# A change to a kernel

A Trainium2 kernel in raw Bass. Each change is traced through the code before it is run; then its result is given, and at the end why.

## The inputs

The reference program's inputs, by name, type and shape:

~~~text
x: float32 [3125, 256]
src: int32 [50000]
dst: int32 [50000]
L0_gnn_W1_l: float32 [256, 256]
L0_gnn_W1_r: float32 [256, 256]
L0_gnn_b1: float32 [256]
L0_gnn_W2_l: float32 [256, 256]
L0_gnn_W2_r: float32 [256, 256]
L0_gnn_b2: float32 [256]
L0_ffn_router_w: float32 [8, 256]
L0_ffn_w1: float32 [8, 256, 256]
L0_ffn_b1: float32 [8, 256]
L0_ffn_w2: float32 [8, 256, 256]
L0_ffn_b2: float32 [8, 256]
~~~

## The kernel

This version passes the check below. Parts that the changes do not touch are left out, as marked.

~~~python
from contextlib import ExitStack
import concourse.bass as bass
from concourse import mybir
F32 = mybir.dt.float32
F16 = mybir.dt.float16
I32 = mybir.dt.int32
U32 = mybir.dt.uint32
ALU = mybir.AluOpType
ACT = mybir.ActivationFunctionType
AX = mybir.AxisListType
RMAX = bass.bass_isa.ReduceOp.max
P = 128
EPS = 1e-5
EXPONENT_AT = 23
def build(nc, x, src, dst, w1l, w1r, b1, w2l, w2r, b2, router_w, ew1, eb1, ew2, eb2, out):
    N, D = x.shape
    E = src.shape[0]
    KD = D // P
    NT = -(-N // P)
    LAST = N - (NT - 1) * P
    WD = 4
    KEYS = NT * WD
    GW = 8
    HALF = 4
    TILE_GROUPS = P // (GW * WD)
    NW = -(-N // (GW * WD)) * GW
    NGROUP = NW // GW
    WPP = 112
    NG = NW // WPP
    PARTS = ((0, 4), (4, NG))
    RUN = 125
    FIRSTS = 4
    CHUNK = FIRSTS * RUN
    NCH = E // CHUNK
    ALL_COLS = 400
    ALL_ROWS = E // ALL_COLS
    AC = NT * P
    NE = router_w.shape[0]
    TOPK = 2
    BATCH = 4
    FIRST_OF = (0, 4, 8, 12, 16, 20, 23)
    NB = len(FIRST_OF)
    IN_BATCH = [b - a for a, b in zip(FIRST_OF, FIRST_OF[1:] + (NT,))]
    KEPT = 2 * BATCH
    LAST_AT = (NB - 1) * BATCH + IN_BATCH[-1] - 1
    SUMS = 4
    REGION = N + P + (-(N + P)) % 16
    MAX_TILES = (TOPK * N) // P + NE
    MIN_TILES = (TOPK * N) // P
    XW = D + 8
    COEF, CHOSEN, NODE_ID = D, D + TOPK, D + 2 * TOPK
    ACC_ROWS = (NT + 1) * P
    ACC_PARTS = 5
    assert N % ACC_PARTS == 0
    MIN_PAIRS = (TOPK * N) // P // 2
    NTAB = MAX_TILES + 6
    assert NCH <= P and NCH * CHUNK == E and ALL_ROWS <= P and ALL_ROWS * ALL_COLS == E
    assert max(IN_BATCH) <= BATCH and FIRST_OF[-1] + BATCH <= NB * BATCH
    assert NW == NG * WPP and N <= NW * WD <= AC and KEYS <= P and GW == 2 * HALF and HALF * P == 512
    with ExitStack() as ctx:
        def sb(name, shape, dt):
            return ctx.enter_context(nc.sbuf_tensor(name, shape, dt))
        def sem(name):
            return ctx.enter_context(nc.semaphore(name))
        bank = [ctx.enter_context(nc.psum_tensor(f"bank{i}", [P, 512], F32)) for i in range(4, 8)]
        counts_ps = ctx.enter_context(nc.psum_tensor("counts_ps", [P, 4, 512], F32))
        z1_dram = nc.dram_tensor("z1_dram", (NT * P, D), F32, kind="Internal").ap()
        z2_dram = nc.dram_tensor("z2_dram", (NT * P, D), F32, kind="Internal").ap()
        y2_dram = nc.dram_tensor("y2_dram", (NT * P, 2 * D), F16, kind="Internal").ap()
        acc_dram = nc.dram_tensor("acc_dram", (ACC_ROWS, D), F32, kind="Internal").ap()
        xs_dram = nc.dram_tensor("xs_dram", (NE * REGION + P, XW), F32, kind="Internal").ap()
# ... lines 72 to 106 left out
        STEP = 4
        STEPS = ALL_COLS // STEP
# ... lines 109 to 113 left out
        def early(shape, dt, parts=P):
            n = 1 if dt is F16 else 2
            for d in shape:
                n *= d
            a = adj_flat[0:parts, used[0]:used[0] + n].bitcast(dt)
            used[0] += n + n % 2
            assert used[0] <= NT * AC - AC
            return a.rearrange("p (a b) -> p a b", b=shape[1]) if len(shape) == 2 else a
# ... lines 122 to 153 left out
        def later(shape, dt, flat=onehots, used=oh_used):
            n = 1
            for d in shape:
                n *= d
            a = flat[:, used[0]:used[0] + 2 * n].bitcast(dt)
            used[0] += 2 * n
            if len(shape) == 2:
                a = a.rearrange("p (a b) -> p a b", b=shape[1])
            if len(shape) == 3:
                a = a.rearrange("p (a b c) -> p a b c", b=shape[1], c=shape[2])
            return a
        def later_h(shape):
            n = shape[0] if len(shape) == 1 else shape[0] * shape[1]
            a = onehots[:, oh_used[0]:oh_used[0] + n]
            oh_used[0] += n + n % 2
            return a if len(shape) == 1 else a.rearrange("p (a b) -> p a b", b=shape[1])
        tok = ([w_flat[:, k * XW:(k + 1) * XW] for k in range(2 * KD - 1)] + [lo_t[:, 0:2 * XW].bitcast(F32)]
               + [later([XW], F32) for _ in range(KEPT - 2 * KD)])
        pad_t = biases[:, 0:XW]
# ... lines 173 to 188 left out
        before = later_h([BATCH + 1, NE])
# ... lines 190 to 199 left out
        FREE_TILES = 2 * KD * D // P
        ew1_sb, ew2_sb, eb_sb = (adj[:, n * NE:(n + 1) * NE, 0:2 * KD * D].bitcast(F32) for n in range(3))
        assert 3 * NE <= NT and KD == 2
        def ew(of, e, k):
            return of[:, bass.ds(e, 1), k * D:(k + 1) * D].rearrange("p a n -> p (a n)")
        moe_used = [2 * KD * D]
        def expert(shape, dt):
            n = 2
            for d in shape:
                n *= d
            if moe_used[0] % AC == 0:
                moe_used[0] += 2 * KD * D
            if moe_used[0] // AC != (moe_used[0] + n - 1) // AC:
                moe_used[0] = (moe_used[0] // AC + 1) * AC + 2 * KD * D
            assert moe_used[0] % AC + n <= AC
            return later(shape, dt, adj_flat, moe_used)
        xe = [expert([XW], F32) for _ in range(2)]
        xe_t = [expert([D], F32) for _ in range(2)]
        hb = [expert([D], F32) for _ in range(2)]
        ge = [expert([D], F32) for _ in range(2)]
        ge_t = [expert([D], F32) for _ in range(2)]
        ye = [expert([D], F32) for _ in range(2)]
        ysum = [expert([D], F32) for _ in range(2)]
        ids = [expert([1], U32) for _ in range(2)]
        cof = [expert([1], F32) for _ in range(2)]
        match = [expert([TOPK], F32) for _ in range(2)]
        row_meta = expert([NTAB, XW - D], F32)
        cnt = expert([NE], F32)
        end_i = expert([NE], I32)
        nt_i = expert([NE], I32)
# ... lines 230 to 237 left out
        tab_ef = expert([NTAB], F32)
        tab_ei = expert([NTAB // 2], I32)
        tab_fi = expert([NTAB], I32)
        tab_ri = expert([NTAB], I32)
        npair_i = expert([2], I32)
        names = ["edges_in", "x_in", "w_in", "consts", "iota", "first_ge", "firsts", "chunk_ix", "start_ix",
# ... lines 244 to 247 left out
                 "masks", "prefix", "slots", "flag_out", "all_in", "all_free", "all_keys", "all_onehot",
                 "all_counted", "all_window", "all_kept", "all_done", "deg_eq", "deg_counted", "all_degrees",
                 "held", "pool_held", "pool_step", "z1_in", "table", "ends", "padded", "zeros", "meta_in",
                 "ew_in", "xe_tr", "xe_t_in", "hid", "hb_in", "ge_in", "ge_tr", "ge_t_in", "ye_ps", "ye_in", "ye_taken",
                 "added", "out_done"]
        S = {n: sem(n) for n in names}
        NQ = 5
        y2_in = [sem(f"y2_in{c}") for c in range(NQ)]
        chain = sem("dve_chain")
        chunk_in = [sem(f"chunk_in{q}") for q in range(2)]
        run_in = [sem(f"run_in{q}") for q in range(2)]
        scattered = [sem(f"scattered{q}") for q in range(2)]
        xe_in = [sem(f"xe_in{h}") for h in range(2)]
        ye_out = [sem(f"ye_out{h}") for h in range(2)]
        block = ctx.enter_context(nc.Block())
        runs_src = src[0:E].rearrange("(p c) -> p c", c=RUN)
        runs_dst = dst[0:E].rearrange("(p c) -> p c", c=RUN)
        chunks = dst.rearrange("(p c) -> p c", c=CHUNK)
        runs_of_dst = dst.rearrange("(p c) -> p c", c=RUN)
        def tile_rows(ap, t):
            return ap[bass.ds(t * P, P), :]
        def pad_experts(engine, of):
            engine.wait_ge(S["ends"], 1)
            engine.wait_ge(S["zeros"], 1)
            for e in of:
                end = engine.value_load(end_i[0:1, e:e + 1], min_val=e * REGION, max_val=e * REGION + N)
                engine.dma_start(xs_dram[bass.ds(end, P), :], pad_t).then_inc(S["padded"], 16)
        def copy_out(engine, parts):
            engine.wait_ge(S["added"], 1)
            for c in parts:
                at = slice(c * (N // ACC_PARTS), (c + 1) * (N // ACC_PARTS))
                engine.dma_start(out[at, :], acc_dram[at, :]).then_inc(S["out_done"], 16)
        @block.sync
        def _(sp):
# ... lines 282 to 334 left out
            def node_tile(t):
                sp.wait_ge(S["zx_taken"], t + 1)
                sp.dma_start(zi[:, :], tile_rows(z2_dram, t + 1)).then_inc(S["z_in"], 16)
                sp.dma_start(xt[:, :], tile_rows(x, t + 1)).then_inc(S["x_in"], 16)
                sp.wait_ge(S["u_ready"], t + 1)
                sp.dma_start(tile_rows(acc_dram, t), uo).then_inc(S["u_out"], 16)
            with sp.Fori(0, FREE_TILES) as t:
                node_tile(t)
            with sp.Fori(0, NE) as e:
                node_tile(e + FREE_TILES)
                sp.wait_ge(S["agg"], NT + FREE_TILES)
                for to, w_e in ((ew1_sb, ew1), (ew2_sb, ew2)):
                    sp.dma_start(to[:, bass.ds(e, 1), :].rearrange("p a (k n) -> p (a k) n", n=D),
                                 w_e[bass.ds(e, 1), :, :].rearrange("a (k p) n -> p (a k) n", p=P)
                                 ).then_inc(S["ew_in"], 16)
                for n, b_e in enumerate((eb1, eb2)):
                    sp.dma_start(ew(eb_sb, e, n), b_e[bass.ds(e, 1), :].to_broadcast((P, D))).then_inc(S["ew_in"], 16)
            with sp.Fori(FREE_TILES + NE, NT - 2) as t:
                node_tile(t)
# ... lines 354 to 356 left out
            for t in range(NT - 2, NT):
                sp.wait_ge(S["u_ready"], t + 1)
                sp.dma_start(acc_dram[t * P:(t + 1) * P, :], uo).then_inc(S["u_out"], 16)
            pad_experts(sp, range(0, NE // 2))
            sp.wait_ge(S["table"], 1)
            pairs = sp.value_load(npair_i[0:1, 0:1], min_val=MIN_PAIRS, max_val=(MAX_TILES + 1) // 2)
            def rows_of_pair(i):
                return [sp.value_load(tab_ri[0:1, bass.ds(i * 2 + h, 1)], min_val=0, max_val=NE * REGION)
                        for h in range(2)]
            def load_pair(i, rows_at=None):
                for h, row in enumerate(rows_at or rows_of_pair(i)):
                    sp.dma_start(xe[h], xs_dram[bass.ds(row, P), :]).then_inc(xe_in[h], 16)
            first_rows = rows_of_pair(0)
            sp.wait_ge(S["padded"], 16 * NE)
            sp.wait_ge(ye_out[1], 16)
            for q in range(2):
                sp.wait_ge(scattered[q], 16 * TOPK * len(range(q, NT, 2)))
            load_pair(0, first_rows)
            sp.wait_ge(S["xe_tr"], 1)
            sp.wait_ge(S["meta_in"], 2)
            load_pair(1)
            with sp.Fori(0, pairs) as i:
                sp.wait_ge(S["xe_tr"], i + 2)
                sp.wait_ge(S["meta_in"], i * 2 + 4)
                load_pair(i + 2)
            copy_out(sp, range(0, 3))
            sp.wait_ge(S["out_done"], 16 * ACC_PARTS)
        @block.gpsimd
        def _(pool):
            g = nc.gpsimd
            g.iota(wstart, [[WD, NW]], base=0, channel_multiplier=0).then_inc(S["iota"], 1)
            g.iota(wlo_i, [[WD * WPP, NG]], base=0, channel_multiplier=WD).then_inc(S["iota"], 1)
            g.iota(iota_4[:, :, :], [[1, P], [0, HALF]], base=1, channel_multiplier=0,
                   allow_small_or_imprecise_dtypes=True).then_inc(S["iota"], 1)
            pool.wait_ge(S["consts"], 1)
            g.affine_select(out=ident[:, :], in_=ident[:, :], compare_op=ALU.not_equal, fill=1.0, base=0,
                            pattern=[[-1, P]], channel_multiplier=1).then_inc(S["iota"], 1)
            pool.wait_ge(S["chunk_ix"], 1)
            for part, (lo, hi) in enumerate(PARTS):
                for k in range(lo, hi):
# ... lines 397 to 399 left out
            for part, (lo, hi) in enumerate(PARTS):
                pool.wait_ge(S["start_ix"], part + 1)
                for k in range(lo, hi):
                    for r, v in ((run_d, runs_dst), (run_s, runs_src)):
                        g.indirect_dma_start(r[:, k, :], None, v,
                                             bass.IndirectOffsetOnAxis(ap=start_u[:, k:k + 1], axis=1)
                                             ).then_inc(run_in[part], 16)
            pool.wait_ge(S["flag_in"], len(PARTS))
            g.partition_all_reduce(flag_all[:, :], flag[:, :], P, RMAX).then_inc(S["flag_all"], 1)
            with pool.Fori(0, NT) as t:
# ... lines 410 to 412 left out
                g.tensor_tensor(stat[:, 13:14], stat[:, 8:9], stat[:, 12:13], ALU.mult).then_inc(S["rstd_in"], 1)
            pool.wait_ge(S["agg"], 1)
            g.iota(iota_ei, [[1, NE]], base=0, channel_multiplier=0).then_inc(S["iota"], 1)
            g.iota(iota_j, [[1, NTAB]], base=0, channel_multiplier=0).then_inc(S["iota"], 1)
            pool.wait_ge(S["tri_in"], 1)
            g.affine_select(out=node[:, LAST_AT:LAST_AT + 1], in_=node[:, LAST_AT:LAST_AT + 1], compare_op=ALU.is_ge, fill=0.0,
                            base=LAST - 1, pattern=[[0, 1]], channel_multiplier=-1).then_inc(S["iota"], 1)
            g.iota(meta[:, :, NODE_ID - D:NODE_ID - D + 1], [[P, NB * BATCH], [0, 1]], base=0, channel_multiplier=1,
                   allow_small_or_imprecise_dtypes=True).then_inc(S["iota"], 1)
            g.affine_select(out=tri, in_=tri, compare_op=ALU.is_gt, fill=0.0, base=0,
                            pattern=[[1, P]], channel_multiplier=-1).then_inc(S["iota"], 1)
            def root(t):
                pool.wait_ge(S["var_in"], t + NT + 1)
                g.tensor_tensor(stat[:, 8:9], stat[:, 9:10], stat[:, 10:11], ALU.pow).then_inc(S["rstd_in"], 1)
            def scatter(t, j, rows=P):
                pool.wait_ge(S["slots"], j + 1)
                pool.sem_inc(S["pool_held"], 1)
                for k in range(TOPK):
                    g.indirect_dma_start(xs_dram, bass.IndirectOffsetOnAxis(
                        ap=slots[0:rows, t * TOPK + k:t * TOPK + k + 1], axis=0),
                        tok[t % KEPT][0:rows, :], None).then_inc(scattered[t % 2], 16)
                if t > 0:
                    pool.wait_ge(scattered[(t - 1) % 2], ((t - 1) // 2 + 1) * (16 * TOPK))
                    pool.sem_inc(S["tok_free"], 1)
            pool.wait_ge(S["zeros"], 1)
            pool.dma_start(acc_dram[NT * P:, :], pad_t[:, 0:D]).then_inc(ye_out[0], 16)
            pool.dma_start(xs_dram[NE * REGION:, :], pad_t).then_inc(ye_out[1], 16)
            pool.sem_inc(S["tok_free"], KEPT)
            to_scatter = [(t0 + q, j) for j, t0 in enumerate(FIRST_OF) for q in range(IN_BATCH[j])]
            for t in range(NT):
# ... lines 443 to 445 left out
            for t, j in to_scatter[NT - BATCH - 1:]:
                scatter(t, j, LAST if t == NT - 1 else P)
            pool.wait_ge(S["table"], 1)
            pool.wait_ge(S["u_out"], 16 * NT)
            pairs = pool.value_load(npair_i[0:1, 0:1], min_val=MIN_PAIRS, max_val=(MAX_TILES + 1) // 2)
            with pool.Fori(0, pairs) as i:
                for h in range(2):
                    first = pool.value_load(tab_fi[0:1, bass.ds(i * 2 + h, 1)], min_val=0, max_val=MAX_TILES)
                    pool.wait_ge(ye_out[0], (first + 1) // 2 * 16 + 16)
                    pool.wait_ge(ye_out[1], first // 2 * 16 + 16)
                    pool.wait_ge(S["ye_in"], i * 2 + h + 3)
                    pool.sem_inc(S["pool_held"], 1)
                    g.indirect_dma_start(acc_dram, bass.IndirectOffsetOnAxis(ap=ids[h], axis=0), ye[h], None,
                                         compute_op=ALU.add).then_inc(ye_out[h], 16)
            for h in range(2):
                pool.wait_ge(ye_out[h], pairs * 16 + 16)
            pool.sem_inc(S["added"], 1)
        def group_onehots(dve, group, slot):
            dve.wait_ge(S["counted"], group - 1)
            group_onehots_now(group, slot)
        def group_onehots_now(group, slot):
            for oh, n, of in ((oh_src, P, lo_t), (oh_key, KEYS, key_t)):
                last = nc.vector.tensor_tensor(
                    oh[0:RUN, slot, :].rearrange("p (g k w) -> p g k w", g=2, w=HALF),
                    iota_4[0:RUN, 0:n, :].rearrange("p (g k) w -> p g k w", g=1).to_broadcast((RUN, 2, n, HALF)),
                    of[0:RUN, bass.ds(group * GW, GW)].rearrange("p (g a w) -> p g a w", g=2, a=1
                                                                 ).to_broadcast((RUN, 2, n, HALF)), ALU.is_equal)
            last.then_inc(S["onehot"], 1)
        def group_counts(pe, group, slot):
            pe.wait_ge(S["onehot"], group + 1)
            for g in range(2):
                stat_g = oh_src[0:RUN, slot, g * HALF * P:(g + 1) * HALF * P].rearrange("p (k w) -> p k w", w=HALF)
                mov_g = oh_key[0:RUN, slot, g * HALF * KEYS:(g + 1) * HALF * KEYS].rearrange("p (k w) -> p k w", w=HALF)
                for h in range(HALF):
                    last = nc.tensor.matmul(counts_ps[:, 2 * slot + g, h * P:h * P + KEYS],
                                            stat_g[:, :, h:h + 1].rearrange("p k a -> p (k a)"),
                                            mov_g[:, :, h:h + 1].rearrange("p k a -> p (k a)"), start=True, stop=True)
            last.then_inc(S["counted"], 1)
        def group_keep(act, group, slot):
            act.wait_ge(S["counted"], group + 1)
            nc.scalar.activation(
                adj[:, :, bass.ds(group * GW * WD, GW * WD)].rearrange("p b (h d) -> p b h d", d=WD),
                counts_ps[:, 2 * slot:2 * slot + 2, :].rearrange("p g (w c) -> p (g w) c", w=HALF)[:, :, 0:KEYS]
                .rearrange("p h (b d) -> p b h d", d=WD),
                ACT.Copy).then_inc(S["adj_in"], 1)
        @block.vector
        def _(dve):
# ... lines 493 to 495 left out
            def link(ins):
                count[0] += 1
                ins.then_inc(chain, 1)
                dve.wait_ge(chain, base[0] + count[0])
# ... lines 500 to 577 left out
            def stats(t):
                dve.wait_ge(S["x_in"], 16 * (t + 1))
                link(v.bn_stats(stat[:, 0:6], xt[:, :]))
                dve.sem_inc(S["held"], 1)
                link(v.bn_aggr(stat[:, 6:8], stat[:, 0:6]))
                v.tensor_scalar(stat[:, 12:13], stat[:, 6:7], -1.0, None, ALU.mult)
                v.tensor_scalar(stat[:, 9:10], stat[:, 7:8], EPS, None, ALU.add).then_inc(S["var_in"], 1)
            def split_y(t, out_, scale, bias=None):
                dve.wait_ge(S["hi_in"], t + 1)
                last = v.scalar_tensor_tensor(out_[0], bank[1][:, 0:D], scale, out_[1], ALU.mult, ALU.subtract)
                if bias is not None:
                    last = v.tensor_tensor(zt[:, :], bank[1][:, D:2 * D], bias, ALU.add)
                last.then_inc(S["yz_in"], 1)
            def yrow(t):
                return (y[:, bass.ds(t, 1), 0:D].rearrange("p a n -> p (a n)"),
                        y[:, bass.ds(t, 1), D:2 * D].rearrange("p a n -> p (a n)"))
# ... lines 594 to 597 left out
            def phase1(t, first=False, groups=TILE_GROUPS):
                stats(t)
                for q in range(groups):
                    group = t * TILE_GROUPS + q
                    if first and q < 2:
                        group_onehots_now(group, q % 2)
                    else:
                        group_onehots(dve, group, q % 2)
                    if q == min(2, groups - 1) and not first:
                        split_y(t - 1, yrow(t - 1), s1)
# ... lines 608 to 630 left out
                def then(ins, at=0):
                    n[0] += 1
                    ins.then_inc(S["all_keys"], 1)
                    dve.wait_ge(S["all_keys"], at + n[0])
# ... lines 635 to 656 left out
                    dve.sem_inc(S["held"], 1)
# ... lines 658 to 672 left out
            def phase2(t, s):
                dve.wait_ge(S["z_in"], 16 * (t + 1))
                link(v.tensor_tensor(zi[:, :], zi[:, :], b1b[:, :], ALU.add))
                dve.wait_ge(S["agg"], t + 1)
                d = rdeg1[:, bass.ds(t, 1)]
                link(v.scalar_tensor_tensor(zi[:, :], counts_ps[:, s, 0:D], d, zi[:, :], ALU.mult, ALU.add))
                dve.wait_ge(S["nrm_tr"], t + NT)
                v.scalar_tensor_tensor(nrm[:, :], counts_ps[:, s, D:2 * D], d, zi[:, :], ALU.mult, ALU.add
                                       ).then_inc(S["h_in"], 1)
            def phase2_split(t, first=False):
                if first:
                    dve.wait_ge(S["z_out"], 16 * NT)
                else:
                    dve.wait_ge(S["y2_out"], 32 * t)
                split_y(t + NT, (yo[:, 0:D], yo[:, D:2 * D]), s2, b2b[:, :])
# ... lines 688 to 737 left out
                dve.sem_inc(S["held"], 1)
# ... lines 739 to 748 left out
            def each(a, n):
                return a.rearrange("p (t a) -> p t a", a=1).to_broadcast((P, a.shape[1], n))
# ... lines 751 to 755 left out
                dve.sem_inc(S["held"], 1)
# ... lines 757 to 833 left out
            of_pair = tab_ef.rearrange("p (i h) -> p i h", h=2)
            v.scalar_tensor_tensor(tab_ei, of_pair[:, :, 1:2].rearrange("p i h -> p (i h)"), float(NE),
                                   of_pair[:, :, 0:1].rearrange("p i h -> p (i h)"), ALU.mult, ALU.add)
            link(v.tensor_scalar(npair_i[:, 1:2], total, 1.0, None, ALU.add))
            v.tensor_scalar(npair_i[:, 0:1], npair_i[:, 1:2], 1, None, ALU.logical_shift_right).then_inc(S["table"], 1)
            dve.wait_ge(S["ew_in"], 16 * 4 * NE)
            dve.wait_ge(S["table"], 1)
            pairs = dve.value_load(npair_i[0:1, 0:1], min_val=MIN_PAIRS, max_val=(MAX_TILES + 1) // 2)
            def experts_of(i):
                both_of = dve.value_load(tab_ei[0:1, bass.ds(i, 1)], min_val=0, max_val=NE * NE - 1)
                return both_of % NE, both_of // NE
            def hidden(i, es):
                for h in range(2):
                    dve.wait_ge(S["hid"], i * 2 + h + 1)
                    v.tensor_tensor(hb[h], counts_ps[:, 2 + h, 0:D], ew(eb_sb, es[h], 0), ALU.add
                                    ).then_inc(S["hb_in"], 1)
            def keep_meta(i):
                for h in range(2):
                    dve.wait_ge(xe_in[h], i * 16 + 16)
                    v.tensor_copy(row_meta[:, bass.ds(i * 2 + h, 1), :].rearrange("p t c -> p (t c)"), xe[h][:, D:XW]
                                  ).then_inc(S["meta_in"], 1)
            def meta_of(i, h, lo, hi):
                return row_meta[:, bass.ds(i * 2 + h, 1), lo - D:hi - D].rearrange("p t c -> p (t c)")
            def result(i, es, first=False):
                dve.wait_ge(S["meta_in"], i * 2 + 2)
                for h in range(2):
                    link(v.scalar_tensor_tensor(match[h], meta_of(i, h, CHOSEN, NODE_ID), tab_ef[:, bass.ds(i * 2 + h, 1)],
                                                meta_of(i, h, COEF, CHOSEN), ALU.is_equal, ALU.mult))
                    link(v.tensor_reduce(cof[h], match[h], AX.X, ALU.add))
                for h in range(2):
                    dve.wait_ge(S["ye_ps"], i * 2 + h + 1)
                    link(v.tensor_tensor(ysum[h], bank[2 + h][:, 0:D], ew(eb_sb, es[h], 1), ALU.add))
                    dve.sem_inc(S["ye_taken"], 1)
                    if not first:
                        dve.wait_ge(ye_out[h], i * 16 + 16)
                    v.tensor_copy(ids[h], meta_of(i, h, NODE_ID, NODE_ID + 1))
                    v.tensor_scalar(ye[h], ysum[h], cof[h], None, ALU.mult).then_inc(S["ye_in"], 1)
            dve.sem_inc(S["ye_in"], 2)
            dve.sem_inc(S["ye_taken"], 2)
            keep_meta(0)
            hidden(0, experts_of(0))
            keep_meta(1)
            hidden(1, experts_of(1))
            result(0, experts_of(0), True)
            per = 6
            with dve.Fori(1, pairs) as i:
                start = count[0]
                base[0] = (i - 1) * per
                keep_meta(i + 1)
                hidden(i + 1, experts_of(i + 1))
                result(i, experts_of(i))
                assert count[0] - start == per
        @block.tensor
        def _(pe):
            te = nc.tensor
# ... lines 889 to 915 left out
            def transposes(t):
                for k in range(KD):
                    last = te.transpose(bank[0][:, k * P:(k + 1) * P], nrm[:, k * P:(k + 1) * P], ident[:, :])
                last.then_inc(S["nrm_tr"], 1)
            def project_half(t, k, first=False, layer1=False):
                if k == 0:
                    pe.wait_ge(S["nrm_t_in"], t + 1)
                    if not first:
                        pe.wait_ge(S["yz_in"], t)
                        if layer1:
                            pe.wait_ge(S["z1_in"], t)
                last = te.matmul(bank[1][:, :], nrm_t[:, k * P:(k + 1) * P], w[:, k, :],
                                 start=(k == 0), stop=(k == KD - 1))
                if k == KD - 1:
                    last.then_inc(S["projected"], 1)
            def project(t, layer1=False):
                for k in range(KD):
                    project_half(t, k, False, layer1)
            def counts(group, slot, fresh):
                if fresh:
                    pe.wait_ge(S["scaled"], 1)
                else:
                    pe.wait_ge(S["adj_in"], group - 1)
                group_counts(pe, group, slot)
            def phase1(t, first=False, groups=TILE_GROUPS):
                for q in range(groups):
                    counts(t * TILE_GROUPS + q, q % 2, first and q < 2)
                    if q == 1:
                        pe.wait_ge(S["normed"], t + 1)
                        if not first:
                            pe.wait_ge(S["nrm_t_in"], t)
                        transposes(t)
                    if q >= 2:
                        project_half(t, q - 2, first, True)
                if groups == 2:
                    project(t, True)
# ... lines 952 to 955 left out
            def aggregate(t, s, mid=None, ready=None, between={}, sums=counts_ps):
                for b in range(NT):
                    if ready is not None:
                        ready(b)
                    if mid is not None and b == NT // 3:
                        mid()
                    if b in between:
                        between[b]()
                    last = te.matmul(sums[:, s, :], adj[:, b, bass.ds(t * P, P)], y[:, b, :],
                                     start=(b == 0), stop=(b == NT - 1))
                last.then_inc(S["agg"], 1)
            def last_tile_in(b):
                if b == NT - 1:
                    pe.wait_ge(S["yz_in"], NT)
                    pe.wait_ge(S["z1_in"], NT)
            def phase2(t, s, fresh=False, first=False):
                if not fresh:
                    pe.wait_ge(S["h_in"], t - 1)
                def mid():
                    pe.wait_ge(S["h_in"], t)
                    pe.wait_ge(S["nrm_t_in"], t + NT - 1)
                    transposes(t + NT - 1)
                aggregate(t, s, None if first else mid, ready=last_tile_in if fresh and first else None)
                if not first:
                    project(t + NT - 1)
# ... lines 981 to 1015 left out
            def turn_token(t):
                pe.wait_ge(S["normed"], t + 1 + NT)
                pe.wait_ge(S["nrm_t_in"], t + 2 * NT)
                for c in range(KD):
                    last = te.transpose(bank[0][:, c * P:(c + 1) * P], tok[t % KEPT][:, c * P:(c + 1) * P], ident[:, :])
                last.then_inc(S["nrm_tr"], 1)
            def score(t):
                j = max(n for n in range(NB) if FIRST_OF[n] <= t)
                q = t - FIRST_OF[j]
                pe.wait_ge(S["nrm_t_in"], t + 1 + 2 * NT)
                if q == 0 and j > 0:
                    pe.wait_ge(S["logits_in"], j)
                for c in range(KD):
                    last = te.matmul(bank[1][:, q * NE:(q + 1) * NE], nrm_t[:, c * P:(c + 1) * P], rw_t[:, c, :],
                                     start=(c == 0), stop=(c == KD - 1))
                last.then_inc(S["logits"], 1)
            def prefix(j):
                pe.wait_ge(S["masks"], j + 1)
                te.matmul(bank[3][:, 0:BATCH * NE], tri, both.rearrange("p t e -> p (t e)"), start=True, stop=False)
                te.matmul(bank[3][:, 0:BATCH * NE], ones_h, before[:, 0:BATCH, :].rearrange("p t e -> p (t e)"),
                          start=False, stop=True)
                te.matmul(bank[3][:, BATCH * NE:(BATCH + 1) * NE], ones_h,
                          before[:, BATCH:, :].rearrange("p t e -> p (t e)"), start=True, stop=True
                          ).then_inc(S["prefix"], 1)
            def first_reads(b):
                if b % (NT // NQ) == 0:
                    pe.wait_ge(y2_in[b // (NT // NQ)], 16)
# ... lines 1043 to 1060 left out
            prefix(NB - 1)
            def turn_rows(i):
                for h in range(2):
                    pe.wait_ge(xe_in[h], i * 16 + 16)
                    for k in range(KD):
                        last = te.transpose(counts_ps[:, h, k * P:(k + 1) * P], xe[h][:, k * P:(k + 1) * P], ident[:, :])
                last.then_inc(S["xe_tr"], 1)
            pe.wait_ge(S["table"], 1)
            pairs = pe.value_load(npair_i[0:1, 0:1], min_val=MIN_PAIRS, max_val=(MAX_TILES + 1) // 2)
            turn_rows(0)
            pe.wait_ge(S["ew_in"], 16 * 4 * NE)
            def experts_of(i):
                both_of = pe.value_load(tab_ei[0:1, bass.ds(i, 1)], min_val=0, max_val=NE * NE - 1)
                return both_of % NE, both_of // NE
            def hidden(i, es):
                for h in range(2):
                    pe.wait_ge(S["xe_t_in"], i * 2 + h + 1)
                    for k in range(KD):
                        last = te.matmul(counts_ps[:, 2 + h, 0:D], xe_t[h][:, k * P:(k + 1) * P], ew(ew1_sb, es[h], k),
                                         start=(k == 0), stop=(k == KD - 1))
                    last.then_inc(S["hid"], 1)
            def turn_hidden(i):
                for h in range(2):
                    pe.wait_ge(S["ge_in"], i * 2 + h + 1)
                    for k in range(KD):
                        last = te.transpose(bank[h][:, k * P:(k + 1) * P], ge[h][:, k * P:(k + 1) * P], ident[:, :])
                    last.then_inc(S["ge_tr"], 1)
            def result(i, es):
                for h in range(2):
                    pe.wait_ge(S["ge_t_in"], i * 2 + h + 1)
                    pe.wait_ge(S["ye_taken"], i * 2 + h + 1)
                    for k in range(KD):
                        last = te.matmul(bank[2 + h][:, 0:D], ge_t[h][:, k * P:(k + 1) * P], ew(ew2_sb, es[h], k),
                                         start=(k == 0), stop=(k == KD - 1))
                    last.then_inc(S["ye_ps"], 1)
            hidden(0, experts_of(0))
            turn_rows(1)
            turn_hidden(0)
            hidden(1, experts_of(1))
            with pe.Fori(0, pairs) as i:
                result(i, experts_of(i))
                turn_rows(i + 2)
                es = experts_of(i + 2)
                turn_hidden(i + 1)
                hidden(i + 2, es)
        @block.scalar
        def _(act):
            a = nc.scalar
# ... lines 1109 to 1112 left out
            def turn(t, func):
                act.wait_ge(S["nrm_tr"], t + 1)
                act.wait_ge(S["projected"], t)
                a.activation(nrm_t[:, :], bank[0][:, 0:D], func).then_inc(S["nrm_t_in"], 1)
            def high(t, to, scale):
                act.wait_ge(S["projected"], t + 1)
                a.activation(to, bank[1][:, 0:D], ACT.Copy, scale=scale).then_inc(S["hi_in"], 1)
            def phase1(t, first=False, groups=TILE_GROUPS):
                for q in range(groups):
                    if q == 0:
# ... lines 1123 to 1146 left out
            with act.If(act.value_load(flag_i[0:1, 0:1], min_val=0, max_val=1) == 1):
# ... lines 1148 to 1154 left out
                act.sem_inc(S["all_done"], 1)
            def phase2(t, first=False):
                turn(t + NT, ACT.Relu)
                if not first:
                    act.wait_ge(S["y2_out"], 32 * t)
                high(t + NT, yo[:, D:2 * D], scl_i[:, 9:10].bitcast(F32))
# ... lines 1161 to 1163 left out
            def phase3(t):
                act.wait_ge(S["nrm_tr"], t + 1 + 2 * NT)
                a.activation(nrm_t[:, :], bank[0][:, 0:D], ACT.Copy).then_inc(S["nrm_t_in"], 1)
            def powers(j):
                act.wait_ge(S["top"], j + 1)
                a.activation(ex, less, ACT.Exp).then_inc(S["expd"], 1)
# ... lines 1170 to 1173 left out
                    powers(max(n for n in range(NB) if FIRST_OF[n] <= t))
            pad_experts(act, range(NE // 2, NE))
            act.wait_ge(S["table"], 1)
            pairs = act.value_load(npair_i[0:1, 0:1], min_val=MIN_PAIRS, max_val=(MAX_TILES + 1) // 2)
            def turn_rows():
                for h in range(2):
                    a.activation(xe_t[h], counts_ps[:, h, 0:D], ACT.Copy).then_inc(S["xe_t_in"], 1)
            a.activation(scl[:, 14:15], scl[:, 8:9], ACT.Gelu)
            def gelu(i):
                for h in range(2):
                    act.wait_ge(S["hb_in"], i * 2 + h + 1)
                    a.activation(ge[h], hb[h], ACT.Gelu).then_inc(S["ge_in"], 1)
            act.wait_ge(S["xe_tr"], 1)
            turn_rows()
            gelu(0)
            act.wait_ge(S["xe_tr"], 2)
            turn_rows()
            with act.Fori(0, pairs) as i:
                for h in range(2):
                    act.wait_ge(S["ge_tr"], i * 2 + h + 1)
                    a.activation(ge_t[h], bank[h][:, 0:D], ACT.Copy).then_inc(S["ge_t_in"], 1)
                gelu(i + 1)
                act.wait_ge(S["xe_tr"], i + 3)
                turn_rows()
            copy_out(act, range(3, ACC_PARTS))
_INS = ["x", "src", "dst", "L0_gnn_W1_l", "L0_gnn_W1_r", "L0_gnn_b1", "L0_gnn_W2_l", "L0_gnn_W2_r", "L0_gnn_b2",
        "L0_ffn_router_w", "L0_ffn_w1", "L0_ffn_b1", "L0_ffn_w2", "L0_ffn_b2"]
def kernel(**inputs):
# ... lines 1202 to 1207 left out
    for name in _INS:
        a = _np.ascontiguousarray(inputs[name])
        arrays[f"in_{name}"] = a
        args.append(nc.dram_tensor(f"in_{name}", a.shape, _mybir.dt.from_np(a.dtype), kind="ExternalInput").ap())
    out = nc.dram_tensor("out_0", arrays["in_x"].shape, F32, kind="ExternalOutput").ap()
# ... lines 1213 to 1217 left out
~~~

## The check

Each version is built for the chip and then run in the instruction-level simulator with its race detector on. The run must end, and the outputs must be finite and agree with the reference within bounds. A version can fail by a data race, a semaphore race, a deadlock, NaN or inf, wrong values, a read of memory that it has not written, or a refusal by the build. The simulator fills memory that was never written with NaN and refuses most reads of bytes that still belong to an earlier tile. The race detector takes semaphore waits and drains, with what follows from them, as order. Queue order serves between TensorE's matmuls and transposes, except in the row-tile case below; on another engine it does not order a compute instruction's write after an earlier compute instruction's read, whatever the distance. It also counts as data races, when nothing orders them, two engines on one PSUM bank and 32-partition quadrant, reads included; two matmuls from different row tiles of one tiling mode into one bank and quadrant; and two Pool instructions in which different Q7 cores both read or both write the same 16 partitions, the cores being counted from each operand's start partition. A wait on an engine's compute instruction covers its earlier compute instructions. Most reads of SBUF or PSUM bytes last written under another tensor's name are refused, padding included.

## Change 1, to the kernel above

~~~diff
--- before.py
+++ after.py
@@ -52,7 +52,9 @@
     ACC_ROWS = (NT + 1) * P
     ACC_PARTS = 5
     assert N % ACC_PARTS == 0
-    MIN_PAIRS = (TOPK * N) // P // 2
+    MIN_QUADS = (TOPK * N) // P // 4
+    MAX_QUADS = (MAX_TILES + 3) // 4
+    assert 4 * MAX_QUADS + 4 <= MAX_TILES + 6
     NTAB = MAX_TILES + 6
     assert NCH <= P and NCH * CHUNK == E and ALL_ROWS <= P and ALL_ROWS * ALL_COLS == E
     assert max(IN_BATCH) <= BATCH and FIRST_OF[-1] + BATCH <= NB * BATCH
@@ -218,12 +220,12 @@
         hb = [expert([D], F32) for _ in range(2)]
         ge = [expert([D], F32) for _ in range(2)]
         ge_t = [expert([D], F32) for _ in range(2)]
-        ye = [expert([D], F32) for _ in range(2)]
+        ye = [[expert([D], F32) for _ in range(2)] for _ in range(2)]
         ysum = [expert([D], F32) for _ in range(2)]
-        ids = [expert([1], U32) for _ in range(2)]
-        cof = [expert([1], F32) for _ in range(2)]
+        ids = [[expert([1], U32) for _ in range(2)] for _ in range(2)]
         match = [expert([TOPK], F32) for _ in range(2)]
-        row_meta = expert([NTAB, XW - D], F32)
+        tab_c = expert([NTAB], F32)
+        tab_id = expert([NTAB], F32)
         cnt = expert([NE], F32)
         end_i = expert([NE], I32)
         nt_i = expert([NE], I32)
@@ -248,8 +250,8 @@
                  "masks", "prefix", "slots", "flag_out", "all_in", "all_free", "all_keys", "all_onehot",
                  "all_counted", "all_window", "all_kept", "all_done", "deg_eq", "deg_counted", "all_degrees",
                  "held", "pool_held", "pool_step", "z1_in", "table", "ends", "padded", "zeros", "meta_in",
-                 "ew_in", "xe_tr", "xe_t_in", "hid", "hb_in", "ge_in", "ge_tr", "ge_t_in", "ye_ps", "ye_in", "ye_taken",
-                 "added", "out_done"]
+                 "ew_in", "xe_tr", "xe_t_in", "hid", "hb_in", "ge_in", "ge_tr", "ge_t_in", "ye_ps", "ye_in",
+                 "added", "out_done", "ysum_in"]
         S = {n: sem(n) for n in names}
         NQ = 5
         y2_in = [sem(f"y2_in{c}") for c in range(NQ)]
@@ -359,7 +361,7 @@
                 sp.dma_start(acc_dram[t * P:(t + 1) * P, :], uo).then_inc(S["u_out"], 16)
             pad_experts(sp, range(0, NE // 2))
             sp.wait_ge(S["table"], 1)
-            pairs = sp.value_load(npair_i[0:1, 0:1], min_val=MIN_PAIRS, max_val=(MAX_TILES + 1) // 2)
+            quads = sp.value_load(npair_i[0:1, 0:1], min_val=MIN_QUADS, max_val=MAX_QUADS)
             def rows_of_pair(i):
                 return [sp.value_load(tab_ri[0:1, bass.ds(i * 2 + h, 1)], min_val=0, max_val=NE * REGION)
                         for h in range(2)]
@@ -368,17 +370,19 @@
                     sp.dma_start(xe[h], xs_dram[bass.ds(row, P), :]).then_inc(xe_in[h], 16)
             first_rows = rows_of_pair(0)
             sp.wait_ge(S["padded"], 16 * NE)
-            sp.wait_ge(ye_out[1], 16)
+            for h in range(2):
+                sp.wait_ge(ye_out[h], 32)
             for q in range(2):
                 sp.wait_ge(scattered[q], 16 * TOPK * len(range(q, NT, 2)))
             load_pair(0, first_rows)
             sp.wait_ge(S["xe_tr"], 1)
             sp.wait_ge(S["meta_in"], 2)
             load_pair(1)
-            with sp.Fori(0, pairs) as i:
-                sp.wait_ge(S["xe_tr"], i + 2)
-                sp.wait_ge(S["meta_in"], i * 2 + 4)
-                load_pair(i + 2)
+            with sp.Fori(0, quads) as n:
+                for s in range(2):
+                    sp.wait_ge(S["xe_tr"], n * 2 + (s + 2))
+                    sp.wait_ge(S["meta_in"], n * 4 + (2 * s + 4))
+                    load_pair(n * 2 + (s + 2))
             copy_out(sp, range(0, 3))
             sp.wait_ge(S["out_done"], 16 * ACC_PARTS)
         @block.gpsimd
@@ -435,8 +439,10 @@
                     pool.wait_ge(scattered[(t - 1) % 2], ((t - 1) // 2 + 1) * (16 * TOPK))
                     pool.sem_inc(S["tok_free"], 1)
             pool.wait_ge(S["zeros"], 1)
-            pool.dma_start(acc_dram[NT * P:, :], pad_t[:, 0:D]).then_inc(ye_out[0], 16)
-            pool.dma_start(xs_dram[NE * REGION:, :], pad_t).then_inc(ye_out[1], 16)
+            for h in range(2):
+                half = slice(h * (P // 2), (h + 1) * (P // 2))
+                pool.dma_start(acc_dram[NT * P:, :][half, :], pad_t[half, 0:D]).then_inc(ye_out[h], 16)
+                pool.dma_start(xs_dram[NE * REGION:, :][half, :], pad_t[half, :]).then_inc(ye_out[h], 16)
             pool.sem_inc(S["tok_free"], KEPT)
             to_scatter = [(t0 + q, j) for j, t0 in enumerate(FIRST_OF) for q in range(IN_BATCH[j])]
             for t in range(NT):
@@ -447,18 +453,20 @@
                 scatter(t, j, LAST if t == NT - 1 else P)
             pool.wait_ge(S["table"], 1)
             pool.wait_ge(S["u_out"], 16 * NT)
-            pairs = pool.value_load(npair_i[0:1, 0:1], min_val=MIN_PAIRS, max_val=(MAX_TILES + 1) // 2)
-            with pool.Fori(0, pairs) as i:
-                for h in range(2):
-                    first = pool.value_load(tab_fi[0:1, bass.ds(i * 2 + h, 1)], min_val=0, max_val=MAX_TILES)
-                    pool.wait_ge(ye_out[0], (first + 1) // 2 * 16 + 16)
-                    pool.wait_ge(ye_out[1], first // 2 * 16 + 16)
-                    pool.wait_ge(S["ye_in"], i * 2 + h + 3)
-                    pool.sem_inc(S["pool_held"], 1)
-                    g.indirect_dma_start(acc_dram, bass.IndirectOffsetOnAxis(ap=ids[h], axis=0), ye[h], None,
-                                         compute_op=ALU.add).then_inc(ye_out[h], 16)
+            quads = pool.value_load(npair_i[0:1, 0:1], min_val=MIN_QUADS, max_val=MAX_QUADS)
+            with pool.Fori(0, quads) as n:
+                for s in range(2):
+                    for h in range(2):
+                        j = n * 4 + (2 * s + h)
+                        first = pool.value_load(tab_fi[0:1, bass.ds(j, 1)], min_val=0, max_val=MAX_TILES)
+                        pool.wait_ge(ye_out[0], (first + 1) // 2 * 16 + 32)
+                        pool.wait_ge(ye_out[1], first // 2 * 16 + 32)
+                        pool.wait_ge(S["ye_in"], n * 4 + (2 * s + h + 3))
+                        pool.sem_inc(S["pool_held"], 1)
+                        g.indirect_dma_start(acc_dram, bass.IndirectOffsetOnAxis(ap=ids[s][h], axis=0), ye[s][h], None,
+                                             compute_op=ALU.add).then_inc(ye_out[h], 16)
             for h in range(2):
-                pool.wait_ge(ye_out[h], pairs * 16 + 16)
+                pool.wait_ge(ye_out[h], quads * 32 + 32)
             pool.sem_inc(S["added"], 1)
         def group_onehots(dve, group, slot):
             dve.wait_ge(S["counted"], group - 1)
@@ -834,11 +842,11 @@
             of_pair = tab_ef.rearrange("p (i h) -> p i h", h=2)
             v.scalar_tensor_tensor(tab_ei, of_pair[:, :, 1:2].rearrange("p i h -> p (i h)"), float(NE),
                                    of_pair[:, :, 0:1].rearrange("p i h -> p (i h)"), ALU.mult, ALU.add)
-            link(v.tensor_scalar(npair_i[:, 1:2], total, 1.0, None, ALU.add))
-            v.tensor_scalar(npair_i[:, 0:1], npair_i[:, 1:2], 1, None, ALU.logical_shift_right).then_inc(S["table"], 1)
+            link(v.tensor_scalar(npair_i[:, 1:2], total, 3.0, None, ALU.add))
+            v.tensor_scalar(npair_i[:, 0:1], npair_i[:, 1:2], 2, None, ALU.logical_shift_right).then_inc(S["table"], 1)
             dve.wait_ge(S["ew_in"], 16 * 4 * NE)
             dve.wait_ge(S["table"], 1)
-            pairs = dve.value_load(npair_i[0:1, 0:1], min_val=MIN_PAIRS, max_val=(MAX_TILES + 1) // 2)
+            quads = dve.value_load(npair_i[0:1, 0:1], min_val=MIN_QUADS, max_val=MAX_QUADS)
             def experts_of(i):
                 both_of = dve.value_load(tab_ei[0:1, bass.ds(i, 1)], min_val=0, max_val=NE * NE - 1)
                 return both_of % NE, both_of // NE
@@ -850,39 +858,30 @@
             def keep_meta(i):
                 for h in range(2):
                     dve.wait_ge(xe_in[h], i * 16 + 16)
-                    v.tensor_copy(row_meta[:, bass.ds(i * 2 + h, 1), :].rearrange("p t c -> p (t c)"), xe[h][:, D:XW]
-                                  ).then_inc(S["meta_in"], 1)
-            def meta_of(i, h, lo, hi):
-                return row_meta[:, bass.ds(i * 2 + h, 1), lo - D:hi - D].rearrange("p t c -> p (t c)")
-            def result(i, es, first=False):
+                    j = i * 2 + h
+                    v.tensor_copy(tab_id[:, bass.ds(j, 1)], xe[h][:, NODE_ID:NODE_ID + 1])
+                    v.scalar_tensor_tensor(match[h], xe[h][:, CHOSEN:NODE_ID], tab_ef[:, bass.ds(j, 1)],
+                                           xe[h][:, COEF:CHOSEN], ALU.is_equal, ALU.mult,
+                                           accum_out=tab_c[:, bass.ds(j, 1)]).then_inc(S["meta_in"], 1)
+            def result(i, s, es):
                 dve.wait_ge(S["meta_in"], i * 2 + 2)
                 for h in range(2):
-                    link(v.scalar_tensor_tensor(match[h], meta_of(i, h, CHOSEN, NODE_ID), tab_ef[:, bass.ds(i * 2 + h, 1)],
-                                                meta_of(i, h, COEF, CHOSEN), ALU.is_equal, ALU.mult))
-                    link(v.tensor_reduce(cof[h], match[h], AX.X, ALU.add))
-                for h in range(2):
                     dve.wait_ge(S["ye_ps"], i * 2 + h + 1)
-                    link(v.tensor_tensor(ysum[h], bank[2 + h][:, 0:D], ew(eb_sb, es[h], 1), ALU.add))
-                    dve.sem_inc(S["ye_taken"], 1)
-                    if not first:
-                        dve.wait_ge(ye_out[h], i * 16 + 16)
-                    v.tensor_copy(ids[h], meta_of(i, h, NODE_ID, NODE_ID + 1))
-                    v.tensor_scalar(ye[h], ysum[h], cof[h], None, ALU.mult).then_inc(S["ye_in"], 1)
-            dve.sem_inc(S["ye_in"], 2)
-            dve.sem_inc(S["ye_taken"], 2)
+                    dve.wait_ge(S["ye_in"], i * 2 + h + 1)
+                    dve.wait_ge(ye_out[h], i * 16 + 16)
+                    v.tensor_copy(ids[s][h], tab_id[:, bass.ds(i * 2 + h, 1)])
+                    v.tensor_tensor(ysum[h], bank[2 + h][:, 0:D], ew(eb_sb, es[h], 1), ALU.add
+                                    ).then_inc(S["ysum_in"], 1)
             keep_meta(0)
             hidden(0, experts_of(0))
             keep_meta(1)
             hidden(1, experts_of(1))
-            result(0, experts_of(0), True)
-            per = 6
-            with dve.Fori(1, pairs) as i:
-                start = count[0]
-                base[0] = (i - 1) * per
-                keep_meta(i + 1)
-                hidden(i + 1, experts_of(i + 1))
-                result(i, experts_of(i))
-                assert count[0] - start == per
+            with dve.Fori(0, quads) as n:
+                for s in range(2):
+                    i = n * 2 + s
+                    keep_meta(i + 2)
+                    result(i, s, experts_of(i))
+                    hidden(i + 2, experts_of(i + 2))
         @block.tensor
         def _(pe):
             te = nc.tensor
@@ -1066,7 +1065,7 @@
                         last = te.transpose(counts_ps[:, h, k * P:(k + 1) * P], xe[h][:, k * P:(k + 1) * P], ident[:, :])
                 last.then_inc(S["xe_tr"], 1)
             pe.wait_ge(S["table"], 1)
-            pairs = pe.value_load(npair_i[0:1, 0:1], min_val=MIN_PAIRS, max_val=(MAX_TILES + 1) // 2)
+            quads = pe.value_load(npair_i[0:1, 0:1], min_val=MIN_QUADS, max_val=MAX_QUADS)
             turn_rows(0)
             pe.wait_ge(S["ew_in"], 16 * 4 * NE)
             def experts_of(i):
@@ -1088,21 +1087,24 @@
             def result(i, es):
                 for h in range(2):
                     pe.wait_ge(S["ge_t_in"], i * 2 + h + 1)
-                    pe.wait_ge(S["ye_taken"], i * 2 + h + 1)
+                    pe.wait_ge(S["ysum_in"], i * 2 + h + 1)
                     for k in range(KD):
                         last = te.matmul(bank[2 + h][:, 0:D], ge_t[h][:, k * P:(k + 1) * P], ew(ew2_sb, es[h], k),
                                          start=(k == 0), stop=(k == KD - 1))
                     last.then_inc(S["ye_ps"], 1)
+            pe.sem_inc(S["ysum_in"], 2)
             hidden(0, experts_of(0))
             turn_rows(1)
             turn_hidden(0)
             hidden(1, experts_of(1))
-            with pe.Fori(0, pairs) as i:
-                result(i, experts_of(i))
-                turn_rows(i + 2)
-                es = experts_of(i + 2)
-                turn_hidden(i + 1)
-                hidden(i + 2, es)
+            with pe.Fori(0, quads) as n:
+                for s in range(2):
+                    i = n * 2 + s
+                    result(i, experts_of(i))
+                    turn_rows(i + 2)
+                    es = experts_of(i + 2)
+                    turn_hidden(i + 1)
+                    hidden(i + 2, es)
         @block.scalar
         def _(act):
             a = nc.scalar
@@ -1174,7 +1176,7 @@
                     powers(max(n for n in range(NB) if FIRST_OF[n] <= t))
             pad_experts(act, range(NE // 2, NE))
             act.wait_ge(S["table"], 1)
-            pairs = act.value_load(npair_i[0:1, 0:1], min_val=MIN_PAIRS, max_val=(MAX_TILES + 1) // 2)
+            quads = act.value_load(npair_i[0:1, 0:1], min_val=MIN_QUADS, max_val=MAX_QUADS)
             def turn_rows():
                 for h in range(2):
                     a.activation(xe_t[h], counts_ps[:, h, 0:D], ACT.Copy).then_inc(S["xe_t_in"], 1)
@@ -1188,13 +1190,29 @@
             gelu(0)
             act.wait_ge(S["xe_tr"], 2)
             turn_rows()
-            with act.Fori(0, pairs) as i:
+            def turn_hidden(i):
                 for h in range(2):
                     act.wait_ge(S["ge_tr"], i * 2 + h + 1)
                     a.activation(ge_t[h], bank[h][:, 0:D], ACT.Copy).then_inc(S["ge_t_in"], 1)
-                gelu(i + 1)
-                act.wait_ge(S["xe_tr"], i + 3)
-                turn_rows()
+            def weigh(i, s):
+                for h in range(2):
+                    act.wait_ge(S["ysum_in"], i * 2 + h + 3)
+                    act.wait_ge(ye_out[h], i * 16 + 16)
+                    a.activation(ye[s][h], ysum[h], ACT.Copy, scale=tab_c[:, bass.ds(i * 2 + h, 1)]
+                                 ).then_inc(S["ye_in"], 1)
+            act.sem_inc(S["ye_in"], 2)
+            turn_hidden(0)
+            gelu(1)
+            act.wait_ge(S["xe_tr"], 3)
+            turn_rows()
+            with act.Fori(0, quads) as n:
+                for s in range(2):
+                    i = n * 2 + s
+                    turn_hidden(i + 1)
+                    weigh(i, s)
+                    gelu(i + 2)
+                    act.wait_ge(S["xe_tr"], i + 4)
+                    turn_rows()
             copy_out(act, range(3, ACC_PARTS))
 _INS = ["x", "src", "dst", "L0_gnn_W1_l", "L0_gnn_W1_r", "L0_gnn_b1", "L0_gnn_W2_l", "L0_gnn_W2_r", "L0_gnn_b2",
         "L0_ffn_router_w", "L0_ffn_w1", "L0_ffn_b1", "L0_ffn_w2", "L0_ffn_b2"]
~~~

### Trace

1. The diff in order, without judgement.
- Constants: `MIN_PAIRS` becomes `MIN_QUADS`, and `MAX_QUADS` and an assert against `NTAB` are added.
- Buffers: `ye` and `ids` become 2x2, indexed `[s][h]`. `cof` and `row_meta` go, and `tab_c` and `tab_id` (`[NTAB]`, F32) come.
- Semaphores: `ye_taken` goes, `ysum_in` comes.
- SP: waits for 32 on both `ye_out[h]`. The loop runs over quads with `s` in 0..1 and loads pair `n*2+s+2`.
- Pool: the two zero DMAs become four half DMAs. The accumulate loop goes by quads, and its thresholds gain 16.
- DVE: `npair_i` becomes (total+3)>>2. `keep_meta` computes the coefficient with `accum_out`. `result` writes `ids` and `ysum`. The loop order is `keep_meta(i+2)`, `result(i)`, `hidden(i+2)`.
- PE: `ysum_in` replaces `ye_taken`, and the loop is by quads.
- ACT: `turn_hidden` and `weigh` are new. The prologue gains `turn_hidden(0)`, `gelu(1)` and one `turn_rows`. The loop runs `turn_hidden(i+1)`, `weigh(i,s)`, `gelu(i+2)`, a wait on `xe_tr` and `turn_rows`.

2. Table range. With Q quads, i runs 0..2Q-1. The highest pair loaded is 2Q+1, whose entries are 4Q+2 and 4Q+3. `assert 4 * MAX_QUADS + 4 <= MAX_TILES + 6` keeps 4Q+3 inside `NTAB`. The fill of the tables for dummy tiles is left out and is not guessed at.

3. Space. `row_meta` held NTAB*8 words and is replaced by 2*NTAB. Two more `ye` of D=256 words are added, 512 in all. With FIRST_OF ending at 23 and one tile after it, NT is 24, so 2N/P is near 47 and NTAB is above 50. The saving of 6*NTAB is at least 300 words, which makes net growth small. No sum is needed.

4. Operands. `v.scalar_tensor_tensor(match[h], xe[h]..., tab_ef[...], xe[h]..., accum_out=tab_c[...])` reads SBUF only, and all its operands start at partition 0. `ACT.Copy, scale=tab_c[...]` takes a `[P,1]` SBUF scale, which the Trainium skill allows for ACTIVATE. Whether `accum_out` sums on this builder is not printed. The skill describes an accumulator output, but not this builder's operator for it.

5. Are `tab_c` and `tab_id` ordered for their readers? `result(i)` waits `meta_in` ≥ 2i+2, and keep_meta(i) brings it exactly there. ACT waits `ysum_in` ≥ 2i+h+3, an increment that DVE makes after that wait. Both reads are covered.

6. `ysum_in`. PE adds 2 first. DVE adds one per (i,h) only after `ye_ps`, which follows PE's add in PE order. PE result(0) needs 1 and 2, from its own add. Result(1) needs 3 and 4, from DVE result(0). ACT weigh(0) needs 3 and 4 as well. The mixed sources are ordered.

7. Is `ysum[h]` overwritten while ACT reads it? `dve.wait_ge(S["ye_in"], i * 2 + h + 1)` at i=1, h=0 wants 3: ACT's 2 plus weigh(0,0). The read is then done.

8. The initial `ye_out[h]` holds 32 from two DMAs. Can `weigh(0)`'s wait for 16 be met by either of them? SP waited for 32 on both before `load_pair(0)`, and DVE waits on `xe_in` before `result(0)`, so both increments precede that wait.

9. `ye_out[h]` later. Accumulate DMA number i brings it to 48+16i. DVE and ACT wait 16i+16 before reusing `ids[s][h]` and `ye[s][h]`, meaning DMA i-2 has finished. At i=2 the wait is 48, for DMA 0. DMA 1 on the same semaphore may already be issued: Pool issues it after `ye_in` ≥ 5+h, with `ye_out` thresholds set only by `first`. If `first` is the same for both (its computation is left out), nothing makes Pool wait for DMA 0 in between. Previously the single `ye[h]` forced DMA i-1 to finish before DMA i. Now some engine increments of DMA 1 could fill the count of 48 while DMA 0 is unfinished. This is the hazard that the Trainium skill describes for two DMAs in flight sharing one semaphore. A semaphore race is possible here, dependent on the table and the timing.

10. Buffer order on PE and ACT, middle trip i=4. PE runs result(4), turn_rows(6), turn_hidden(5), hidden(6). ACT runs turn_hidden(5), weigh(4), gelu(6), turn_rows(7).
- `ge_t` rewritten for 5: ACT waits `ge_tr` of turn_hidden(5), which follows result(4) on PE.
- `ge` rewritten for 6: ACT had waited for turn_hidden(5).
- `xe_t` rewritten for 7: it follows PE turn_rows(7), which comes after hidden(6).
- bank[h] rewritten by turn_hidden(5): result(4) had waited for `ge_t_in` of 4.
- `hb` rewritten for 6: `hid` of 6 follows `xe_t_in` of 6, issued after gelu(5).
All are ordered.

11. Does the middle trip progress? ACT's wait `xe_tr` ≥ 4+4=8 needs PE turn_rows(7), in PE's trip 5. That trip first runs result(5), needing `ge_t_in` of 5 (given at the start of ACT trip 4) and `ysum_in` from DVE result(4). SP load_pair(7) needs `xe_tr` ≥ 7 and keep_meta(6), done in DVE trip 4. The middle trip passes, with ACT one PE trip ahead in `turn_rows`.

12. The ends, counted. PE calls `turn_rows(0)`, `turn_rows(1)` and then `turn_rows(i + 2)` for i=0..2Q-1. Each call adds one through `last.then_inc(S["xe_tr"], 1)`, giving 2+2Q. ACT waits for 1, 2 and 3 in its prologue, then `act.wait_ge(S["xe_tr"], i + 4)`. At i=2Q-1 that is 2Q+3. With Q=12, PE gives 26 in total and ACT wants 27. In the earlier kernel PE gave pairs+2 and ACT's last wait was (pairs-1)+3 = pairs+2, which fits exactly. No hunk adds another increment of `xe_tr`, and a spare one in the left-out lines would count pairs early in the SP and ACT waits.

13. Do the other waits of the last trip pass, so that ACT reaches this one? `ge_tr` for pair 2Q comes from PE's last turn_hidden. gelu(2Q+1) needs DVE hidden(2Q+1), fed by PE hidden(2Q+1). That needs `xe_t_in` of 2Q+1, supplied by ACT at i=2Q-2. PE's last result needs `ysum_in` from DVE result(2Q-2). All are met, and PE then ends its loop. ACT stays at 2Q+3.

14. Consequence: ACT never reaches `copy_out(act, range(3, ACC_PARTS))`. SP copies parts 0 to 2, giving `out_done` 48, and waits for `16 * ACC_PARTS` = 80. Both engines wait for ever, for any Q ≥ 1.

15. Pool's end: each `ye_out[h]` gets 32+16*2Q, equal to the wait `quads * 32 + 32`. Pool ends normally.

16. Weighing. The missing 27th `xe_tr` increment is certain on every schedule and table. The shared `ye_out[h]` in step 9 is a possible semaphore race that would be met earlier if the detector sees two accumulates in flight. It depends on `first` from left-out lines. The certain fault ranks first, so the forecast is a hang on ACT's last trip, with the semaphore race as the main alternative.

Verdict before the run: it deadlocks (chance of passing: 3 in 100).

### Result

The version failed with a semaphore race.

~~~text
SemaphoreRace: DVE (I-5965) waits for semaphore $197 ye_out0 >= 48, which can be met by Pool (I-991) (incremented it to 48) and also by Pool (I-1067) (incremented it to 64): on hardware the wait may pass after either.
~~~

## Trying a fix

Step 9 found this fault: `ye_out0 >= 48` is DVE's wait in `result(2)`, I-991 is accumulate 0, reaching 48, and I-1067 is accumulate 1, reaching 64 in flight. The repair gives each `ye[s][h]` its own semaphore. Step 12's missing `xe_tr` increment also needs mending, by moving ACT's `turn_rows`.

~~~diff
--- before.py
+++ after.py
@@ -261,5 +261,5 @@
         scattered = [sem(f"scattered{q}") for q in range(2)]
         xe_in = [sem(f"xe_in{h}") for h in range(2)]
-        ye_out = [sem(f"ye_out{h}") for h in range(2)]
+        ye_out = [sem(f"ye_out{r}") for r in range(4)]
         block = ctx.enter_context(nc.Block())
         runs_src = src[0:E].rearrange("(p c) -> p c", c=RUN)
@@ -371,6 +371,6 @@
             first_rows = rows_of_pair(0)
             sp.wait_ge(S["padded"], 16 * NE)
-            for h in range(2):
-                sp.wait_ge(ye_out[h], 32)
+            for r in range(4):
+                sp.wait_ge(ye_out[r], 16)
             for q in range(2):
                 sp.wait_ge(scattered[q], 16 * TOPK * len(range(q, NT, 2)))
@@ -443,5 +443,5 @@
                 half = slice(h * (P // 2), (h + 1) * (P // 2))
                 pool.dma_start(acc_dram[NT * P:, :][half, :], pad_t[half, 0:D]).then_inc(ye_out[h], 16)
-                pool.dma_start(xs_dram[NE * REGION:, :][half, :], pad_t[half, :]).then_inc(ye_out[h], 16)
+                pool.dma_start(xs_dram[NE * REGION:, :][half, :], pad_t[half, :]).then_inc(ye_out[2 + h], 16)
             pool.sem_inc(S["tok_free"], KEPT)
             to_scatter = [(t0 + q, j) for j, t0 in enumerate(FIRST_OF) for q in range(IN_BATCH[j])]
@@ -460,12 +460,13 @@
                         j = n * 4 + (2 * s + h)
                         first = pool.value_load(tab_fi[0:1, bass.ds(j, 1)], min_val=0, max_val=MAX_TILES)
-                        pool.wait_ge(ye_out[0], (first + 1) // 2 * 16 + 32)
-                        pool.wait_ge(ye_out[1], first // 2 * 16 + 32)
+                        for r in range(3):
+                            pool.wait_ge(ye_out[r], (first + (3 - r)) // 4 * 16 + 16)
+                        pool.wait_ge(ye_out[3], first // 4 * 16 + 16)
                         pool.wait_ge(S["ye_in"], n * 4 + (2 * s + h + 3))
                         pool.sem_inc(S["pool_held"], 1)
                         g.indirect_dma_start(acc_dram, bass.IndirectOffsetOnAxis(ap=ids[s][h], axis=0), ye[s][h], None,
-                                             compute_op=ALU.add).then_inc(ye_out[h], 16)
-            for h in range(2):
-                pool.wait_ge(ye_out[h], quads * 32 + 32)
+                                             compute_op=ALU.add).then_inc(ye_out[2 * s + h], 16)
+            for r in range(4):
+                pool.wait_ge(ye_out[r], quads * 16 + 16)
             pool.sem_inc(S["added"], 1)
         def group_onehots(dve, group, slot):
@@ -864,10 +865,10 @@
                                            xe[h][:, COEF:CHOSEN], ALU.is_equal, ALU.mult,
                                            accum_out=tab_c[:, bass.ds(j, 1)]).then_inc(S["meta_in"], 1)
-            def result(i, s, es):
+            def result(i, n, s, es):
                 dve.wait_ge(S["meta_in"], i * 2 + 2)
                 for h in range(2):
                     dve.wait_ge(S["ye_ps"], i * 2 + h + 1)
                     dve.wait_ge(S["ye_in"], i * 2 + h + 1)
-                    dve.wait_ge(ye_out[h], i * 16 + 16)
+                    dve.wait_ge(ye_out[2 * s + h], n * 16 + 16)
                     v.tensor_copy(ids[s][h], tab_id[:, bass.ds(i * 2 + h, 1)])
                     v.tensor_tensor(ysum[h], bank[2 + h][:, 0:D], ew(eb_sb, es[h], 1), ALU.add
@@ -881,5 +882,5 @@
                     i = n * 2 + s
                     keep_meta(i + 2)
-                    result(i, s, experts_of(i))
+                    result(i, n, s, experts_of(i))
                     hidden(i + 2, experts_of(i + 2))
         @block.tensor
@@ -1195,8 +1196,8 @@
                     act.wait_ge(S["ge_tr"], i * 2 + h + 1)
                     a.activation(ge_t[h], bank[h][:, 0:D], ACT.Copy).then_inc(S["ge_t_in"], 1)
-            def weigh(i, s):
+            def weigh(i, n, s):
                 for h in range(2):
                     act.wait_ge(S["ysum_in"], i * 2 + h + 3)
-                    act.wait_ge(ye_out[h], i * 16 + 16)
+                    act.wait_ge(ye_out[2 * s + h], n * 16 + 16)
                     a.activation(ye[s][h], ysum[h], ACT.Copy, scale=tab_c[:, bass.ds(i * 2 + h, 1)]
                                  ).then_inc(S["ye_in"], 1)
@@ -1204,14 +1205,12 @@
             turn_hidden(0)
             gelu(1)
-            act.wait_ge(S["xe_tr"], 3)
-            turn_rows()
             with act.Fori(0, quads) as n:
                 for s in range(2):
                     i = n * 2 + s
                     turn_hidden(i + 1)
-                    weigh(i, s)
+                    act.wait_ge(S["xe_tr"], i + 3)
+                    turn_rows()
+                    weigh(i, n, s)
                     gelu(i + 2)
-                    act.wait_ge(S["xe_tr"], i + 4)
-                    turn_rows()
             copy_out(act, range(3, ACC_PARTS))
 _INS = ["x", "src", "dst", "L0_gnn_W1_l", "L0_gnn_W1_r", "L0_gnn_b1", "L0_gnn_W2_l", "L0_gnn_W2_r", "L0_gnn_b2",
~~~

Each semaphore now has one accumulate in flight, because its next one follows DVE's wait for the last. The four zeroing DMAs give each 16, and each ends at 16+16Q. ACT's last `xe_tr` wait is 2Q+2, PE's total. Risks: up to three dummy tiles in the last quad may add to the same spare rows at once, depending on left-out `tab_fi` code, and `accum_out` is not yet proved by values. Passing is somewhat more likely than not. Chance of passing: 60 in 100.

The patched version passed the check.

The run confirms that separate semaphores for the four buffers and the moved `turn_rows` pass together; neither was tested alone, and nothing was run on a chip. The patch cures both faults and keeps the doubled buffers. It gives up ACT's turning of rows one pair further ahead. The forecast's clash of dummy tiles, a guess at left-out lines, did not show, and the values bore out `accum_out`.

## Why change 1 failed

The Trainium skill gives the rule: increments of two DMAs in flight on one semaphore can together meet a wait before the first has landed. Before the change, each single `ye[h]` was refilled only after its previous accumulate had finished. With two buffers, Pool may issue accumulate 1 on `ye_out[0]` while accumulate 0 runs, so 48 no longer shows that accumulate 0 has finished. A chip is exposed too (not run): ACT's `weigh(2)` has the same wait, and could overwrite `ye[0][0]` while a DMA engine still reads it for accumulate 0. For the hang, a last wait may not exceed the increments made in total.

The trace in hindsight. Step 16 went wrong: it ranked "The missing 27th `xe_tr` increment" first as certain. The hang lies in the last trip, while the race lies at i=2, in the second quad. The detector judges order, so no unlucky timing is needed.

Step 9 had the wait, the value 48 and the rule, but set them aside as dependent on "the table and the timing". Only the table matters. Its condition, "If `first` is the same for both", holds here. Tile 0 can be issued at all only with `first` = 0. For j=2, `(first + 1) // 2 * 16 + 32` is 32 for `first` = 0 and 48 or more otherwise, which would make Pool wait for the first accumulate. The message shows that it did not, so `first` was 0 there too, though the lines that fill `tab_fi` are left out.

Step 3's NT of 24 is also false. `FIRST_OF` and the assert on `IN_BATCH` allow 24 to 27. `NW * WD` is N rounded up to a multiple of 32 and must be a multiple of 448, which leaves only 25. N is then above 3104, so the token choices fill at least 49 tiles, and Q is at least 13 if the left-out `total` counts those tiles. Step 12's Q=12, with its 26 and 27, therefore serves only as an example. The formulas of steps 12 to 14 still recount: PE gives 2Q+2 and ACT wants 2Q+3. The failing run stopped before that hang, so no run showed it. The patched version does not have it: its last wait is `i + 3`, or 2Q+2.

To carry over. When a DMA's source buffer is doubled but its completion semaphore is not, check whether the refill wait for DMA i-2 can be reached with DMA i-1 already issued on that semaphore. Where two faults are found, place each in its loop trip before ranking them.
